# A change to a kernel

A Trainium2 kernel in raw Bass. Each change is traced through the code before it is run; then its result is given, and at the end why.

## The inputs

The reference program's inputs, by name, type and shape:

~~~text
x: float32 [16, 56, 256]
ctx_1024: float32 [16, 1500, 128]
mask_BxS2_bf1: bool [16, 1500]
L0_xattn_Wq: float32 [256, 2048]
L0_xattn_Wk: float32 [128, 1024]
L0_xattn_Wv: float32 [128, 1024]
L0_xattn_Wo: float32 [2048, 256]
L0_ffn_factors: float32 [8, 256, 256]
L0_ffn_bias: float32 [256]
L1_xattn_Wq: float32 [256, 2048]
L1_xattn_Wk: float32 [128, 2048]
L1_xattn_Wv: float32 [128, 2048]
L1_xattn_Wo: float32 [2048, 256]
L1_xattn_gq: float32 [128]
L1_xattn_gk: float32 [128]
L1_ffn_w_router: float32 [256, 16]
L1_ffn_we1: float32 [16, 256, 128]
L1_ffn_we3: float32 [16, 256, 128]
L1_ffn_we2: float32 [16, 128, 256]
L1_ffn_ws1: float32 [256, 512]
L1_ffn_ws3: float32 [256, 512]
L1_ffn_ws2: float32 [512, 256]
~~~

## The kernel

This version passes the check below. Parts that the changes do not touch are left out, as marked.

~~~python
import collections
import itertools
from collections import namedtuple
from contextlib import ExitStack
import concourse.bass as bass
from concourse import mybir
F32 = mybir.dt.float32
F32R = mybir.dt.float32r
BF16 = mybir.dt.bfloat16
U8 = mybir.dt.uint8
ALU = mybir.AluOpType
ACT = mybir.ActivationFunctionType
AX = mybir.AxisListType
B, QS, D = 16, 56, 256
S, C = 1500, 128
H, HD, G0 = 16, 128, 8
KT, NT = 125, 12
QW, HALF = H * QS, H * QS // 2
TT, NTT = 112, 8
KC = D // 128
RANK, E, HS = 8, 16, 512
NEXP = E + HS // 128
TOPK = 4
LN_EPS = 1e-5
RMS_EPS = 1e-5
MASKED = 32768.0
# ... lines 27 to 37 stand in the diff
    def add(kind, b):
        JOBS.append(Job(kind, b, made[kind, b]))
        made[kind, b] += 1
        return len(JOBS) - 1
    for b in range(B):
        for t in range(NT):
# ... lines 44 to 50 stand in the diff
    return COUNTS[kinds][n]
def job_at(kind, b, i):
    return JOBS.index(Job(kind, b, i))
def first_of(b, kind):
    return job_at(kind, b, 0)
def last_of(b, kinds):
    return max(n for t in range(NT) for n in STEP_JOBS.get((b, t), []) if JOBS[n].kind in kinds)
ORDER = [("S", 0, 0), ("S", 0, 1), ("S", 1, 0), ("S", 1, 1), ("D", 0, 0), ("D", 0, 1), ("-", 0, 0)]
ORDER += [("S", t, half) for t in range(2, NT) for half in range(2)]
assert len(ORDER) % 3 == 0
def need(eng, sem, value):
    if isinstance(value, int) and value <= 0:
        return
    eng.wait_ge(sem, value)
def layer_norm_vector(dve, m, s):
# ... lines 66 to 73 left out
    dve.reciprocal(m.rstd[:, :], m.std[:, :]).then_inc(s.ln_rstd, 1)
    dve.wait_ge(s.ln_rstd, 1)
    for j in range(NTT):
        dve.tensor_scalar(m.xn[:, j, :], m.x[:, j, :], m.meanvar[:, j, 0:1], m.rstd[:, j:j + 1],
                          ALU.subtract, ALU.mult).then_inc(s.xn, 1)
# ... lines 79 to 86 left out
PRE = [("fold", 0, i) for i in range(8)] + [("gram", 0, g) for g in range(NG)] + [("valid", 0, 0), ("turn", 0, 0), ("turn", 0, 1)]
# ... lines 88 to 96 left out
    kind, half, i = job
# ... lines 98 to 100 left out
def before_attention(nc, m, a, tag, sem):
# ... lines 102 to 104 left out
    with ExitStack() as ctx:
        sb = lambda n, sh, dt: ctx.enter_context(nc.sbuf_tensor(f"{tag}_{n}", sh, dt))
# ... lines 107 to 109 left out
        wkT0 = m.land[:, 0:G0 * C].rearrange("p (g c) -> p g c", c=C)
        nat = m.spare[0:KT, 0:NT * C].rearrange("p (t c) -> p t c", c=C)
        xn = m.xq[0:TT, :, :].rearrange("p (j a) c -> p j (a c)", a=2)
        wkT1 = sb("wkT1", [HD, H, C], F32)
        fold_hi, fold_lo = sb("fold_hi", [128, H, KC, C], F32R), sb("fold_lo", [128, H, KC, C], F32R)
# ... lines 115 to 117 left out
        msum = sb("msum", [KT, B], F32)
        masku = sb("masku", [KT, B, NT], U8)
        maskf = sb("maskf", [KT, B, NT], F32)
# ... lines 121 to 123 left out
        half_of = lambda half: slice(HALF * half, HALF * half + HALF)
        pair = lambda buf, i: buf[:, 2 * i:2 * i + 2, :, :].rearrange("p h k c -> p (h k c)")
        q_rows = lambda half, h: m.qs[:, 8 * half:8 * half + 8, h, :]
        q_first = m.qs[:, 0, :, :].rearrange("p h q -> p (h q)")
# ... lines 128 to 148 left out
        def _(act):
            def root(half):
                four = slice(4 * half, 4 * half + 4)
                act.wait_ge(s.ln_var, half + 1)
                act.activation(std[:, four], vareps[:, four], ACT.Sqrt).then_inc(s.ln_std, 1)
            for job in PRE_RING:
# ... lines 155 to 160 left out
                if job == ("q", 0, 6):
                    act.wait_ge(s.ld_land, 16)
                    act.activation(m.chi0[:, :], m.land[:, :], ACT.Copy).then_inc(s.ctx_hi, 1)
                if job == ("q", 1, 0):
                    act.wait_ge(s.on_act, copied(("q", 0, 14)))
                    act.wait_ge(s.on_dve, copied(("q", 0, 15)))
                    act.activation(m.qhi0[:, :], q_first, ACT.Copy).then_inc(s.q_hi, 1)
                if job == ("q", 1, 5):
                    act.wait_ge(s.ld_nat, 16)
                    act.wait_ge(s.ready, PRE_RING.index(("turn", 1, 1)) + 1)
                    act.activation(m.xq[:, :, :].bitcast(F32R), nat[:, :, :], ACT.Copy).then_inc(s.nat_hi, 1)
                if kind == "fold":
                    act.wait_ge(s.ready, n)
                    act.activation(pair(fold_hi, i), bank[:, :], ACT.Copy, scale=SCALE).then_inc(s.f_hi, 1)
                elif kind == "gram":
                    act.wait_ge(s.ready, n)
                    act.activation(m.norm_hi[:, 512 * i:512 * i + 512], bank[:, :], ACT.Copy).then_inc(s.g_hi, 1)
                elif kind == "turn":
                    act.wait_ge(s.ready, n)
                    act.activation(xhi[:, i, half_of(half)], bank[:, 0:HALF], ACT.Copy).then_inc(s.x_hi, 1)
                elif kind == "q" and copied_by(job) == "act":
                    act.wait_ge(s.ready, n)
                    act.activation(q_rows(half, i), bank[:, 0:HALF].rearrange("p (b q) -> p b q", q=QS), ACT.Copy).then_inc(s.on_act, 1)
        @block.gpsimd
        def _(pool):
            for i in range(NLOW):
                pool.wait_ge(s.ctx_hi, 1)
                cols = slice(S // NLOW * i, S // NLOW * (i + 1))
                pool.tensor_tensor(m.clo0[:, cols], m.land[:, cols], m.chi0[:, cols].bitcast(F32), ALU.subtract).then_inc(s.ctx_lo, 1)
# ... lines 190 to 192 left out
        def _(dve):
            def norm_sums(half):
# ... lines 195 to 200 left out
                four = slice(4 * half, 4 * half + 4)
                dve.wait_ge(s.ln_aggr, 4 * half + 4)
                dve.tensor_scalar(vareps[:, four], meanvar[:, four, 1], LN_EPS, None, ALU.add).then_inc(s.ln_var, 1)
            def norm_rows(half):
                four = slice(4 * half, 4 * half + 4)
                dve.wait_ge(s.ln_std, half + 1)
                dve.reciprocal(rstd[:, four], std[:, four]).then_inc(s.ln_rstd, 1)
                dve.wait_ge(s.ln_rstd, half + 1)
                for j in range(4 * half, 4 * half + 4):
                    if j >= 6:
                        dve.wait_ge(s.ready, PRE_RING.index(("turn", 0, 1)) + 1)
                    dve.tensor_scalar(xn[:, j % 6, :], m.x[:, j, :], meanvar[:, j, 0:1], rstd[:, j:j + 1],
                                      ALU.subtract, ALU.mult).then_inc(s.xn, 1)
            def side_job(job):
# ... lines 215 to 217 left out
                if kind == "M":
                    t, cols = i // 2, half_of(i % 2)
                    bias = m.mask_bias[:, 0, t:t + 1]
                    if t == 0:
                        dve.wait_ge(s.const, 4)
                        dve.tensor_scalar(m.top[:, cols], bank[0:KT, 0:HALF], bias, None, ALU.add).then_inc(s.side_dve, 1)
                    else:
                        dve.wait_ge(s.side_dve, n - 1)
                        dve.scalar_tensor_tensor(m.top[:, cols], bank[0:KT, 0:HALF], bias, m.top[:, cols], ALU.add, ALU.max).then_inc(s.side_dve, 1)
# ... lines 227 to 229 left out
            def make_shift():
                dve.wait_ge(s.side_dve, len(PRE_SIDE))
                dve.wait_ge(s.ld_const, 32)
                dve.tensor_tensor(m.shift0[:, :].rearrange("p (j c) -> p j c", c=TT),
                                  m.negmax[:, :].unsqueeze(2).to_broadcast([TT, QBLK, TT]),
                                  m.ident[0:TT, 0:TT].unsqueeze(1).to_broadcast([TT, QBLK, TT]),
                                  ALU.mult).then_inc(s.shift, 1)
            def twice_less_high():
                dve.wait_ge(s.nat_hi, 1)
                dve.scalar_tensor_tensor(m.xq[:, :, :], nat[:, :, :], 2.0, m.xq[:, :, :],
                                         ALU.mult, ALU.subtract).then_inc(s.xq, 1)
# ... lines 241 to 243 left out
            for job in PRE:
# ... lines 245 to 257 left out
                if job == ("gram", 0, 1):
                    dve.wait_ge(s.ld_mask, 16)
                    dve.tensor_scalar(m.mask_bias[:, :, :], masku[:, :, :], MASKED, -MASKED, ALU.mult, ALU.add).then_inc(s.const, 1)
# ... lines 261 to 270 left out
                if kind == "fold":
                    dve.wait_ge(s.f_hi, i + 1)
                    dve.scalar_tensor_tensor(pair(fold_lo, i), bank[:, :], SCALE, pair(fold_hi, i).bitcast(F32),
                                             ALU.mult, ALU.subtract).then_inc(s.on_dve, 1)
                elif kind == "gram":
                    dve.wait_ge(s.g_hi, i + 1)
                    cols = slice(512 * i, 512 * i + 512)
                    dve.tensor_tensor(m.norm_lo[:, cols], bank[:, :], m.norm_hi[:, cols].bitcast(F32),
                                      ALU.subtract).then_inc(s.on_dve, 1)
                elif kind == "valid":
                    dve.tensor_scalar(m.valid[:, :], bank[:, 0:B], 1.0, None, ALU.min).then_inc(s.on_dve, 1)
# ... lines 282 to 288 left out
        def _(pe):
# ... lines 290 to 306 left out
            for job in PRE:
# ... lines 308 to 327 left out
                elif kind == "valid":
                    pe.wait_ge(s.mcount, 2)
                    pe.wait_ge(s.const, 1)
                    last = pe.matmul(bank[:, 0:B], m.ones[0:KT, :], msum[:, :], start=True, stop=True)
# ... lines 332 to 340 left out
                    for kc in range(KC):
                        pe.matmul(bank[:, 0:HALF], fold_lo[:, i, kc, :], xhi[:, kc, half_of(half)], start=kc == 0, stop=False)
                        pe.matmul(bank[:, 0:HALF], fold_hi[:, i, kc, :], xlo[:, kc, half_of(half)], start=False, stop=False)
                        last = pe.matmul(bank[:, 0:HALF], fold_hi[:, i, kc, :], xhi[:, kc, half_of(half)],
                                         start=False, stop=kc == KC - 1)
                last.then_inc(s.ready, 1)
def batches(eng, body):
    for b in range(B):
        body(b, b % 2, b + 1 < B, b + 2 < B)
def tile_ahead(lag, b, t):
    if t + lag < NT:
        return [(b, t + lag)]
    return [(b + 1, t + lag - NT)] if b + 1 < B else []
# ... lines 354 to 360 stand in the diff
        sb = lambda n, sh, dt: ctx.enter_context(nc.sbuf_tensor(f"{tag}_{n}", sh, dt))
        psum = lambda n, sh: ctx.enter_context(nc.psum_tensor(f"{tag}_{n}", sh, F32))
        land = m.land
        chi = [m.chi0, sb("chi1", [C, S], F32R)]
        clo = [m.clo0, sb("clo1", [C, S], F32R)]
        nat = [m.spare[0:KT, 0:NT * C].rearrange("p (t c) -> p t c", c=C), sb("nat1", [KT, NT, C], F32)]
        xq = m.xq
        qhi = [m.qhi0, sb("qhi1", [C, QW], F32R)]
        qlo = [m.qlo0, sb("qlo1", [C, QW], F32R)]
        P = [sb(f"probs{i}", [KT, QW], F32) for i in range(NP)]
        acc = sb("acc", [KT, QW], F32)
        top, negmax = m.top, m.negmax
        shift = [m.shift0, sb("shift1", [TT, QW], F32R)]
        prod = [sb(f"prod{i}", [KT, 4, C], F32) for i in range(NPROD)]
# ... lines 375 to 381 stand in the diff
        block = ctx.enter_context(nc.Block())
        def bank_of(kind, t, half):
            return slots[:, ORDER.index((kind, t, half)) % 3, :]
        def wait_bank(pe, b, kind, t, half):
            at = ORDER.index((kind, t, half)) - 3
            while True:
                if at < 0:
                    b, at = b - 1, at + len(ORDER)
                if b < 0:
                    return
                kind, t, half = ORDER[at]
                if kind == "S" and b < B:
                    return pe.wait_ge(s.probs, 2 * (NT * b + t) + half + 1)
                if kind == "D" and b > 0:
                    return pe.wait_ge(s.den_out, 2 * b - 1 + half)
                at -= 3
        def side_done(eng, n):
            if JOBS[n].kind == "V":
                eng.wait_ge(s.side_act, number(n, "V"))
            else:
                eng.wait_ge(s.side_dve, number(n, "MTNA"))
        @block.sync
        def _(sp):
# ... lines 405 to 407 left out
            def load_nat(b):
                need(sp, s.pv, NT * (b - 1))
                need(sp, s.xq, b - 2)
                sp.dma_start(nat[b % 2][:, :, :], a.ctxN[b, :, :, :]).then_inc((s.ld_nat0, s.ld_nat1)[b % 2], 16)
            for b in range(1, B):
                load_nat(b)
                if b + 1 < B:
                    load_land(b + 1)
            sp.wait_ge(s.ctx_lo, NLOW * (B - 1))
            sp.dma_start(m.wvT[:, :, :], a.wvT0).then_inc(s.ld_wv, 16)
            sp.wait_ge(s.pv, NT * (B - 1))
            sp.wait_ge(s.side_pe, last_of(B - 2, "MTNA") + 1)
            sp.dma_start(m.vo[:, :, :], a.wo0).then_inc(s.ld_wo, 16)
        @block.scalar
        def _(act):
            def high_parts(b):
                need(act, s.ld_land, 16 * (b - 1))
                if b >= 2:
                    act.wait_ge(s.scores, 2 * NT * (b - 1))
                    act.wait_ge(s.side_pe, last_of(b - 2, "NA") + 1)
                act.activation(chi[b % 2][:, :], land[:, :], ACT.Copy).then_inc(s.ctx_hi, 1)
                act.activation(qhi[b % 2][:, :], m.qs[:, b, :, :].rearrange("p h q -> p (h q)"), ACT.Copy).then_inc(s.q_hi, 1)
            def nat_high(b):
                act.wait_ge((s.ld_nat0, s.ld_nat1)[b % 2], 16 * ((b + 1) // 2))
# ... lines 432 to 448 stand in the diff
                if t >= NP:
                    need(act, s.acc, (NT - 1) * b + max(1, t - NP))
                else:
                    need(act, s.acc, (NT - 1) * b + t + 1 - NP)
                for i in range(2):
                    act.wait_ge(s.scores, 2 * (NT * b + t) + i + 1)
                    act.activation(P[t % NP][:, HALF * i:HALF * i + HALF], bank_of("S", t, i)[0:KT, 0:HALF], ACT.Exp,
                                   bias=m.mask_bias[:, b, t:t + 1]).then_inc(s.probs, 1)
            def values_out(b):
                act.wait_ge(s.pv, NT * b + NT)
                dst = m.qs[:, b, :, :].rearrange("p (a h) q -> p a (h q)", a=2)
                act.activation(dst, psO[:, :, 0:HALF], ACT.Copy, scale=m.valid[:, b:b + 1]).then_inc(s.o_raw, 1)
# ... lines 461 to 467 stand in the diff
            for b in range(B):
                for t in range(NT):
                    if t == 1 and b > 0:
                        sums_out(b - 1)
                    if t == NT - 1 and b + 2 < B:
                        high_parts(b + 2)
                    for tile in tile_ahead(1, b, t):
                        exp(*tile)
                    for n in STEP_JOBS[b, t]:
                        if JOBS[n].kind == "A":
                            add_up(n)
                        if JOBS[n].kind == "V":
                            i = JOBS[n].i
                            act.wait_ge(s.side_pe, n + 1)
                            act.activation(m.vo[:, 2 * i:2 * i + 2, :], side[n % 3][:, :], ACT.Copy).then_inc(s.side_act, 1)
                values_out(b)
                norms_out(b)
                if b + 1 < B:
                    nat_high(b + 1)
            sums_out(B - 1)
        @block.gpsimd
        def _(pool):
            def context_low(b, i):
                pool.wait_ge(s.ctx_hi, b)
                cols = slice(S // NLOW * i, S // NLOW * (i + 1))
                pool.tensor_tensor(clo[b % 2][:, cols], land[:, cols], chi[b % 2][:, cols].bitcast(F32),
                                   ALU.subtract).then_inc(s.ctx_lo, 1)
            def query_low(b):
                pool.wait_ge(s.q_hi, b)
                if b >= 2:
                    pool.wait_ge(s.scores, 2 * NT * (b - 1))
                pool.tensor_tensor(qlo[b % 2][:, :], m.qs[:, b, :, :].rearrange("p h q -> p (h q)"),
                                   qhi[b % 2][:, :].bitcast(F32), ALU.subtract).then_inc(s.q_lo, 1)
            def add(b, t):
                pool.wait_ge(s.probs, 2 * (NT * b + t + 1))
                if t == 1:
                    need(pool, s.den, 2 * b)
                    pool.tensor_tensor(acc[:, :], P[0][:, :], P[1][:, :], ALU.add).then_inc(s.acc, 1)
                else:
                    pool.wait_ge(s.acc, (NT - 1) * b + t - 1)
                    pool.tensor_tensor(acc[:, :], acc[:, :], P[t % NP][:, :], ALU.add).then_inc(s.acc, 1)
            def halve(n):
# ... lines 510 to 532 stand in the diff
                        elif t == NLOW:
                            query_low(b + 1)
# ... lines 535 to 542 stand in the diff
                b, t, half = JOBS[n].b, JOBS[n].i // 2, JOBS[n].i % 2
                cols = slice(HALF * half, HALF * half + HALF)
                bank = side[n % 3][0:KT, 0:HALF]
                bias = m.mask_bias[:, b, t:t + 1]
                dve.wait_ge(s.side_pe, n + 1)
                if t == 0:
                    dve.tensor_scalar(top[:, cols], bank, bias, None, ALU.add).then_inc(s.side_dve, 1)
                else:
                    dve.wait_ge(s.side_dve, number(job_at("M", b, JOBS[n].i - 2), "MTNA"))
                    dve.scalar_tensor_tensor(top[:, cols], bank, bias, top[:, cols], ALU.add, ALU.max).then_inc(s.side_dve, 1)
            def turn_max(n):
                b, i = JOBS[n].b, JOBS[n].i
                dve.wait_ge(s.side_pe, n + 1)
# ... lines 556 to 558 left out
                if i == 1:
                    dve.wait_ge(s.side_dve, number(n, "MTNA"))
                    need(dve, s.scores, 2 * NT * (b - 1))
                    dve.tensor_tensor(shift[b % 2][:, :].rearrange("p (j c) -> p j c", c=TT),
                                      negmax[:, :].unsqueeze(2).to_broadcast([TT, QBLK, TT]),
                                      m.ident[0:TT, 0:TT].unsqueeze(1).to_broadcast([TT, QBLK, TT]),
                                      ALU.mult).then_inc(s.shift, 1)
            def twice_less_high(b):
                dve.wait_ge(s.nat_hi, b)
                dve.scalar_tensor_tensor(xq[:, :, :].bitcast(F32), nat[b % 2][:, :, :], 2.0, xq[:, :, :].bitcast(F32),
                                         ALU.mult, ALU.subtract).then_inc(s.xq, 1)
            def multiply(n):
                kind, b, i = JOBS[n]
                at = number(n, kind) - 1
                if n == first_of(b, "N"):
# ... lines 574 to 594 stand in the diff
                elif JOBS[n].kind == "T":
                    turn_max(n)
                elif JOBS[n].kind == "A":
                    multiply(n)
                elif JOBS[n].kind == "N":
                    multiply(n)
                    if JOBS[n].i >= LAG_N:
                        add_up(JOBS[n].b, JOBS[n].i - LAG_N)
            for b in range(B):
                for t in range(NT):
                    jobs = STEP_JOBS[b, t]
                    if t == 0 and b > 0:
                        if b + 1 < B:
# ... lines 608 to 618 stand in the diff
                if half == 0 and t == 0:
                    need(pe, s.ctx_lo, NLOW * b)
                    need(pe, s.q_lo, b)
                    need(pe, s.shift, b)
                wait_bank(pe, b, "S", t, half)
                keys = slice(KT * t, KT * t + KT)
                cols = slice(HALF * half, HALF * half + HALF)
                out = bank_of("S", t, half)[0:KT, 0:HALF]
                pe.matmul(out, clo[b % 2][:, keys], qhi[b % 2][:, cols], start=True, stop=False)
                pe.matmul(out, chi[b % 2][:, keys], qlo[b % 2][:, cols], start=False, stop=False)
                pe.matmul(out, chi[b % 2][:, keys], qhi[b % 2][:, cols], start=False, stop=False)
                pe.matmul(out, m.ones_r[:, :], shift[b % 2][:, cols], start=False, stop=True).then_inc(s.scores, 1)
            def values_half(b, t, half):
                if half == 0:
                    pe.wait_ge(s.probs, 2 * (NT * b + t + 1))
                    if t == 0:
                        need(pe, (s.ld_nat0, s.ld_nat1)[b % 2], 16 * ((b + 1) // 2))
                        need(pe, s.o_raw, b)
                cols = slice(HALF * half, HALF * half + HALF)
                last = pe.matmul(psO[:, half, 0:HALF], nat[b % 2][:, t, :], P[t % NP][:, cols], start=t == 0, stop=t == NT - 1)
                if half == 1:
                    last.then_inc(s.pv, 1)
            def sums(b):
                pe.wait_ge(s.acc, (NT - 1) * (b + 1))
                for half in range(2):
                    wait_bank(pe, b + 1, "D", 0, half)
                    pe.matmul(bank_of("D", 0, half)[:, 0:HALF], m.ones[0:KT, :], acc[:, HALF * half:HALF * half + HALF],
                              start=True, stop=True).then_inc(s.den, 1)
            def side_job(n):
                kind, b, i = JOBS[n]
# ... lines 649 to 654 left out
                        pe.wait_ge(s.ctx_hi, b)
                        pe.wait_ge(s.q_hi, b)
                    last = pe.matmul(bank[0:KT, 0:HALF], chi[b % 2][:, KT * t:KT * t + KT],
                                     qhi[b % 2][:, HALF * half:HALF * half + HALF], start=True, stop=True)
                elif kind == "T":
                    if i == 0:
                        side_done(pe, last_of(b - 1, "M"))
                    for c in range(4):
                        j = 4 * i + c
                        last = pe.transpose(bank[0:TT, KT * c:KT * c + KT], top[:, TT * j:TT * j + TT], m.ident[0:KT, 0:KT])
                elif kind == "V":
                    pe.wait_ge(s.ld_wv, 16)
                    pe.wait_ge(s.ld_wo, 16)
# ... lines 668 to 674 stand in the diff
                last.then_inc(s.side_pe, 1)
            for half in range(2):
                scores_half(0, 0, half)
            for b in range(B):
                for t in range(NT):
                    jobs = list(STEP_JOBS[b, t])
                    def side_jobs(count):
                        for n in jobs[:count]:
                            side_job(n)
                        del jobs[:count]
                    for half in range(2):
                        for tile in tile_ahead(1, b, t):
                            scores_half(*tile, half)
                        if half == 1 and t == 0 and b > 0:
                            sums(b - 1)
                        side_jobs(len(jobs) // (4 - half))
                    values_half(b, t, 0)
                    side_jobs(len(jobs) // 2)
                    values_half(b, t, 1)
                    side_jobs(len(jobs))
            sums(B - 1)
def second_attention(nc, m, a, tag, sem):
    s = semaphores(sem, tag, [
        "ld_land", "ld_nat0", "ld_nat1", "ctx_hi", "ctx_lo", "q_hi", "q_lo", "scores", "scaled", "probs", "pv", "acc",
        "den", "inv", "o_raw", "o_done", "fold_pe", "fold_act", "fold_dve", "y_pe", "y_act"])
    LAG, NP = 2, 3
    with ExitStack() as ctx:
        sb = lambda n, sh, dt: ctx.enter_context(nc.sbuf_tensor(f"{tag}_{n}", sh, dt))
        psum = lambda n, sh: ctx.enter_context(nc.psum_tensor(f"{tag}_{n}", sh, F32))
        land = m.land
        chi = [sb(f"chi{i}", [C, S], F32R) for i in range(2)]
        clo = [sb(f"clo{i}", [C, S], F32R) for i in range(2)]
        nat = [m.nat0, sb("nat1", [KT, NT, C], F32)]
        qhi = [sb(f"qhi{i}", [C, QW], F32R) for i in range(2)]
        qlo = [sb(f"qlo{i}", [C, QW], F32R) for i in range(2)]
        scaled = [sb(f"scaled{i}", [KT, QW], F32) for i in range(2)]
        P = [sb(f"probs{i}", [KT, QW], F32) for i in range(NP)]
        acc = sb("acc", [KT, QW], F32)
        inv = sb("inv", [C, 2, HALF], F32)
# ... lines 714 to 720 left out
        def _(sp):
# ... lines 722 to 724 left out
            def load_nat(b, par):
                need(sp, s.pv, NT * (b - 1))
# ... lines 727 to 735 left out
        def _(act):
            def high_parts(b, par):
                need(act, s.ld_land, 16 * b)
                need(act, s.scores, NT * (b - 1))
                act.activation(chi[par][:, :], land[:, :], ACT.Copy).then_inc(s.ctx_hi, 1)
                act.activation(qhi[par][:, :], m.qs[:, bass.ds(b, 1), :, :].rearrange("p o h q -> p (o h q)"),
                               ACT.Copy).then_inc(s.q_hi, 1)
            def exp(b, par, t):
                need(act, s.pv, NT * b + t + 1 - NP)
                if t >= NP:
                    need(act, s.acc, (NT - 1) * b + max(1, t - NP))
                else:
                    need(act, s.acc, (NT - 1) * b + t + 1 - NP)
                act.wait_ge(s.scaled, NT * b + t + 1)
                act.activation(P[t % NP][:, :], scaled[t % 2][:, :], ACT.Exp).then_inc(s.probs, 1)
            def values_out(b):
                act.wait_ge(s.pv, NT * b + NT)
                dst = m.qs[:, bass.ds(b, 1), :, :].rearrange("p o (a h) q -> p (o a) (h q)", a=2)
                act.activation(dst, psO[:, :, 0:HALF], ACT.Copy).then_inc(s.o_raw, 1)
# ... lines 755 to 763 left out
            def keep_fold(i):
                act.wait_ge(s.fold_pe, i + 1)
                act.activation(fold_rows(i), fold_bank(i), ACT.Copy).then_inc(s.fold_act, 1)
# ... lines 767 to 773 left out
            act.wait_ge(s.ctx_lo, B)
            for i in range(KC):
                act.wait_ge(s.y_pe, i + 1)
                act.activation(land[:, HALF * i:HALF * i + HALF], slots[:, 0, i, 0:HALF], ACT.Copy).then_inc(s.y_act, 1)
        @block.gpsimd
        def _(pool):
# ... lines 780 to 782 left out
            def add(b, par, t):
                pool.wait_ge(s.probs, NT * b + t + 1)
                if t == 1:
                    need(pool, s.den, b)
                    pool.tensor_tensor(acc[:, :], P[0][:, :], P[1][:, :], ALU.add).then_inc(s.acc, 1)
                else:
                    pool.wait_ge(s.acc, (NT - 1) * b + t - 1)
                    pool.tensor_tensor(acc[:, :], acc[:, :], P[t % NP][:, :], ALU.add).then_inc(s.acc, 1)
# ... lines 791 to 799 left out
        def _(dve):
            def scale_scores(b, par, t):
                dve.wait_ge(s.scores, NT * b + t + 1)
                need(dve, s.probs, NT * b + t - 1)
                src = slots[0:KT, t % 2, :, 0:HALF].rearrange("p a (h q) -> p a h q", q=QS)
                rk = m.rk[:, bass.ds(b, 1), t, :].rearrange("p o (a h) -> p (o a) h", a=2).unsqueeze(3)
                dve.tensor_tensor(scaled[t % 2][:, :].rearrange("p (a h q) -> p a h q", a=2, q=QS), src,
                                  rk.to_broadcast([KT, 2, H // 2, QS]), ALU.mult).then_inc(s.scaled, 1)
            def query_low(b, par):
                dve.wait_ge(s.q_hi, b + 1)
                dve.tensor_tensor(qlo[par][:, :], m.qs[:, bass.ds(b, 1), :, :].rearrange("p o h q -> p (o h q)"),
                                  qhi[par][:, :].bitcast(F32), ALU.subtract).then_inc(s.q_lo, 1)
            def invert(b):
                dve.wait_ge(s.den, b + 1)
                need(dve, s.o_done, 2 * b)
                for half in range(2):
                    dve.reciprocal(inv[:, half, :], norm_banks[:, half, 0:HALF]).then_inc(s.inv, 1)
            def normalise(b):
                dve.wait_ge(s.o_raw, b + 1)
                o = m.qs[:, bass.ds(b, 1), :, :].rearrange("p o (a h) q -> p (o a) (h q)", a=2)
                for half in range(2):
                    dve.wait_ge(s.inv, 2 * b + half + 1)
                    dve.tensor_tensor(o[:, half, :], inv[:, half, :], o[:, half, :], ALU.mult).then_inc(s.o_done, 1)
            def body(b, par, nxt, nxt2):
                start = isinstance(b, int) and b == 0
                for t in range(NT):
                    for bt, tt in tile_ahead(LAG, b, t):
                        scale_scores(bt, bt % 2, tt)
                    if t == 0 and not start:
                        invert(b - 1)
                    if t == 1 and not start:
                        normalise(b - 1)
# ... lines 832 to 844 left out
            invert(B - 1)
            normalise(B - 1)
        @block.tensor
        def _(pe):
            def scores_half(b, par, t, half):
# ... lines 850 to 854 left out
                keys = slice(KT * t, KT * t + KT)
                cols = slice(HALF * half, HALF * half + HALF)
                out = slots[0:KT, t % 2, half, 0:HALF]
                pe.matmul(out, clo[par][:, keys], qhi[par][:, cols], start=True, stop=False)
                pe.matmul(out, chi[par][:, keys], qlo[par][:, cols], start=False, stop=False)
                last = pe.matmul(out, chi[par][:, keys], qhi[par][:, cols], start=False, stop=True)
                if half == 1:
                    last.then_inc(s.scores, 1)
            def values_half(b, par, t, half):
                if half == 0:
                    pe.wait_ge(s.probs, NT * b + t + 1)
                    if t == 0:
                        need(pe, (s.ld_nat0, s.ld_nat1)[par], 8 * (b + par))
                        need(pe, s.o_raw, b)
# ... lines 869 to 871 left out
                cols = slice(HALF * half, HALF * half + HALF)
                last = pe.matmul(psO[:, half, 0:HALF], nat[par][:, t, :], P[t % NP][:, cols], start=t == 0, stop=t == NT - 1)
                if half == 1:
                    last.then_inc(s.pv, 1)
            def sums(b):
                pe.wait_ge(s.acc, (NT - 1) * (b + 1))
                need(pe, s.inv, 2 * b)
# ... lines 879 to 881 left out
                for half in range(2):
                    last = pe.matmul(norm_banks[:, half, 0:HALF], m.ones[0:KT, :], acc[:, HALF * half:HALF * half + HALF],
                                     start=True, stop=True)
                last.then_inc(s.den, 1)
# ... lines 886 to 902 left out
            def values_fold(i, heads):
                for h in heads:
                    last = pe.matmul(slots[:, 0, i, 0:HALF], m.vo[:, h, 128 * i:128 * i + 128], m.qs[:, 0:8, h, :], start=h == 0, stop=h == H - 1)
# ... lines 906 to 914 left out
            pe.wait_ge(s.scaled, NT * B)
            pe.wait_ge(s.o_done, B)
            values_fold(0, range(0, 4))
            sums(B - 1)
# ... lines 919 to 940 left out
def layer_norm_half_vector(dve, m, s, half):
# ... lines 942 to 947 left out
    four = slice(4 * half, 4 * half + 4)
# ... lines 949 to 951 left out
    dve.reciprocal(m.rstd[:, four], m.std[:, four]).then_inc(s.ln_rstd, 1)
    dve.wait_ge(s.ln_rstd, half + 1)
    for j in tiles:
        dve.tensor_scalar(m.xn[:, j, :], m.x[:, j, :], m.meanvar[:, j, 0:1], m.rstd[:, j:j + 1],
                          ALU.subtract, ALU.mult).then_inc(s.xn, 1)
def layer_norm_half_scalar(act, m, s, half):
    four = slice(4 * half, 4 * half + 4)
    act.wait_ge(s.ln_var, half + 1)
    act.activation(m.std[:, four], m.vareps[:, four], ACT.Sqrt).then_inc(s.ln_std, 1)
def between_layers(nc, m, a, tag, sem):
# ... lines 962 to 965 left out
    with ExitStack() as ctx:
        sb = lambda n, sh, dt: ctx.enter_context(nc.sbuf_tensor(f"{tag}_{n}", sh, dt))
# ... lines 968 to 973 left out
        wkT = sb("wkT", [HD, H, C], F32)
# ... lines 975 to 985 left out
        qs_of = lambda half, h: m.qs[:, 8 * half:8 * half + 8, h, :]
        wide = lambda bank: bank[:, 0:HALF].rearrange("p (b q) -> p b q", q=QS)
        @block.sync
        def _(sp):
            sp.dma_start(fac[:, :, :, :], a.factors).then_inc(s.ld_fac, 16)
            sp.dma_start(bias[:, :], a.bias.to_broadcast([TT, D])).then_inc(s.ld_bias, 16)
# ... lines 992 to 1001 left out
        def _(pool):
# ... lines 1003 to 1006 left out
            for half in range(2):
                pool.wait_ge(s1.xn, 4 * half + 4)
                four = m.x[:, 4 * half:4 * half + 4, :]
                pool.tensor_tensor(four, four, bias[:, :].unsqueeze(1).to_broadcast([TT, 4, D]), ALU.add).then_inc(s.bias, 1)
        @block.scalar
        def _(act):
# ... lines 1013 to 1015 left out
            def round_inverse(half):
                act.wait_ge(s.rinv, half + 1)
                act.wait_ge(s.zero, 4)
                act.activation(rhi[half][0:H, :], rinv[half][:, :], ACT.Copy).then_inc(s.r_hi, 1)
            act.activation(ident_r[:, :], m.ident[:, :], ACT.Copy).then_inc(s.ident_r, 1)
            for job in MID:
                kind, half, i = job
                cols = slice(HALF * half, HALF * half + HALF)
# ... lines 1024 to 1039 left out
                if kind == "y":
                    act.activation(yT[:, i, cols], bank[:, 0:HALF], ACT.Copy).then_inc(s.on_act, 1)
                elif kind in ("t1", "t2"):
                    act.activation(m.xnT[:, i, cols], bank[:, 0:HALF], ACT.Copy).then_inc(s.on_act, 1)
                elif kind == "q":
                    need(act, s.ms, H * half + i - 1)
                    act.activation(sq[i % 2][:, :], bank[:, 0:HALF], ACT.Square).then_inc(s.sq, 1)
                    act.activation(qs_of(half, i), wide(bank), ACT.Copy).then_inc(s.on_act, 1)
                else:
                    act.activation(qs_of(half, i), wide(bank), ACT.Copy).then_inc(s.on_act, 1)
        @block.vector
        def _(dve):
            def invert(half):
                dve.wait_ge(s.std, half + 1)
                dve.reciprocal(rinv[half][:, :], std[half][:, :]).then_inc(s.rinv, 1)
                dve.wait_ge(s.r_hi, half + 1)
                dve.wait_ge(s.zero, 4)
                dve.tensor_tensor(rlo[half][0:H, :], rinv[half][:, :], rhi[half][0:H, :].bitcast(F32), ALU.subtract).then_inc(s.r_lo, 1)
# ... lines 1058 to 1060 left out
            dve.tensor_scalar(gain[:, :], gains[:, 0:1], gains[:, 1:2], SCALE, ALU.mult, ALU.mult).then_inc(s.gain, 1)
            for job in RING:
# ... lines 1063 to 1065 left out
                if job == ("r", 0, 0):
                    invert(0)
                    dve.wait_ge(s.gain, 1)
                    dve.wait_ge(s.rk_std, 1)
                if job == ("r", 0, 12):
                    invert(1)
# ... lines 1072 to 1079 left out
                elif kind == "f":
                    dve.wait_ge(s.bias, half + 1)
                    two = m.x[:, 4 * half + 2 * i:4 * half + 2 * i + 2, :]
                    dve.scalar_tensor_tensor(two, bank[0:TT, :].rearrange("p (j d) -> p j d", d=D), float(RANK) ** -0.5, two,
                                             ALU.mult, ALU.add).then_inc(s.on_dve, 1)
# ... lines 1085 to 1088 left out
                else:
# ... lines 1090 to 1093 left out
                    dve.scalar_tensor_tensor(qn[i % 2][:, :].rearrange("p (b q) -> p b q", q=QS), wide(bank), gain[:, 0:1],
                                             qs_of(half, i), ALU.mult, ALU.mult).then_inc(s.on_dve, 1)
                    if half == 0:
                        dve.reciprocal(m.rk[:, i, :, :], m.rk[:, i, :, :]).then_inc(s.rk_inv, 1)
        @block.tensor
        def _(pe):
            for job in MID:
                kind, half, i = job
                cols = slice(HALF * half, HALF * half + HALF)
# ... lines 1103 to 1137 left out
                elif kind == "q":
# ... lines 1139 to 1141 left out
                    for kc in range(KC):
                        last = pe.matmul(bank[:, 0:HALF], wq[:, kc, HD * i:HD * i + HD], m.xnT[:, kc, cols],
                                         start=kc == 0, stop=kc == KC - 1)
                elif kind == "r":
                    pe.wait_ge(s.r_lo, half + 1)
                    pe.wait_ge(s.ident_r, 1)
                    one = ident_r[:, i:i + 1].to_broadcast([128, 128])
# ... lines 1149 to 1164 left out
def group_of(u):
    return next(g for g, (units, half) in enumerate(GROUPS) if u in units)
# ... lines 1167 to 1170 left out
def after_attention(nc, m, a, out, tag, sem):
    s = semaphores(sem, tag, LN_SEMAPHORES + ["ld_r", "ld_e", "pad", "o_pe", "o_dve", "y_pe", "y_act", "t_pe", "t_act", "x_hi", "x_lo",
                 "route", "logit", "exp", "best", "rest", "rt", "cw", "w_hi", "w_lo", "h1", "h3", "silu", "hid", "h_hi", "h_lo", "y", "add", "st_out"])
    with ExitStack() as ctx:
        sb = lambda n, sh, dt: ctx.enter_context(nc.sbuf_tensor(f"{tag}_{n}", sh, dt))
# ... lines 1176 to 1196 left out
        half_of = lambda half: slice(HALF * half, HALF * half + HALF)
# ... lines 1198 to 1206 left out
        def _(sp):
# ... lines 1208 to 1215 left out
            for half in range(2):
                for i in range(2):
                    sp.wait_ge(s.add, 4 * (len(GROUPS) - 2 + half) + 2 * i + 2)
                    tiles = slice(4 * half + 2 * i, 4 * half + 2 * i + 2)
# ... lines 1220 to 1222 left out
        def _(act):
            def weights_high(e):
# ... lines 1225 to 1227 left out
                act.activation(whi[e % NW][:, :], we[e % NWE][:, :], ACT.Copy).then_inc(s.w_hi, 1)
            def tokens_high(half):
                for kc in range(KC):
                    n = 2 * half + kc
                    act.wait_ge(s.t_pe, n + 1)
                    act.activation(m.xnT[:, kc, half_of(half)], bank_t(n)[:, 0:HALF], ACT.Copy).then_inc(s.t_act, 1)
                act.wait_ge(s.t_act, 2 * half + 2)
                act.activation(xhi[:, :, half_of(half)], m.xnT[:, :, half_of(half)], ACT.Copy).then_inc(s.x_hi, 1)
            def values_out(i):
                act.wait_ge(s.y_pe, i + 1)
                act.activation(yT[1][:, i, :], bank_y(i)[:, 0:HALF], ACT.Copy).then_inc(s.y_act, 1)
# ... lines 1239 to 1242 left out
            def hidden_high(u):
# ... lines 1244 to 1246 left out
                act.activation(hhi[u % NPART][:, :], hid[u % NHID][:, :], ACT.Copy).then_inc(s.h_hi, 1)
# ... lines 1248 to 1294 left out
        def _(dve):
# ... lines 1296 to 1301 left out
            def hidden(u):
# ... lines 1303 to 1305 left out
                dve.tensor_tensor(hid[u % NHID][:, :], bank_h3(u)[:, 0:HALF], silu[u % 2][:, :], ALU.mult).then_inc(s.hid, 1)
# ... lines 1307 to 1312 left out
            def add_rows(g, i):
# ... lines 1314 to 1317 left out
                for j in range(2 * i, 2 * i + 2):
                    weight = 1.0 / (TOPK + 1.0) if e < SHARED else cw[:, 4 * half + j, e - SHARED:e - SHARED + 1]
                    row = m.x[:, 4 * half + j, :]
                    dve.scalar_tensor_tensor(row, bank_out(half, j), weight, row, ALU.mult, ALU.add).then_inc(s.add, 1)
            def norm_sums(half):
# ... lines 1323 to 1328 left out
                four = slice(4 * half, 4 * half + 4)
                dve.wait_ge(s.ln_aggr, 4 * half + 4)
                dve.tensor_scalar(m.vareps[:, four], m.meanvar[:, four, 1], LN_EPS, None, ALU.add).then_inc(s.ln_var, 1)
            def norm_rows(half):
                four = slice(4 * half, 4 * half + 4)
                dve.wait_ge(s.ln_std, half + 1)
                dve.reciprocal(m.rstd[:, four], m.std[:, four]).then_inc(s.ln_rstd, 1)
                dve.wait_ge(s.ln_rstd, half + 1)
                for j in range(4 * half, 4 * half + 4):
                    dve.tensor_scalar(m.xn[:, j, :], m.x[:, j, :], m.meanvar[:, j, 0:1], m.rstd[:, j:j + 1],
                                      ALU.subtract, ALU.mult).then_inc(s.xn, 1)
            def logits():
# ... lines 1341 to 1344 left out
                dve.tensor_tensor(lsub[:, :, :], lg, lmax[:, :].unsqueeze(2).to_broadcast([TT, NTT, E]),
# ... lines 1346 to 1356 left out
            def weights():
# ... lines 1358 to 1362 left out
                dve.reciprocal(rtop[:, :], top[:, :]).then_inc(s.rt, 1)
                dve.wait_ge(s.rt, 3)
                dve.scalar_tensor_tensor(cw[:, :, :], sel[:, :, :], TOPK / (TOPK + 1.0),
                                         rtop[:, :].unsqueeze(2).to_broadcast([TT, NTT, E]), ALU.mult, ALU.mult).then_inc(s.cw, 1)
# ... lines 1367 to 1403 left out
        def _(pe):
            def gates(u):
# ... lines 1406 to 1409 left out
                for which, bank, made, free in ((0, bank_h1(u), s.h1, s.silu), (1, bank_h3(u), s.h3, s.hid)):
                    need(pe, free, u - 1)
                    for kc in range(KC):
                        rows = slice(256 * which + 128 * kc, 256 * which + 128 * kc + 128)
# ... lines 1414 to 1416 left out
                    last.then_inc(made, 1)
            def rows_out(g):
# ... lines 1419 to 1423 left out
                for j in range(4):
                    tokens = slice(TT * j, TT * j + TT)
# ... lines 1426 to 1436 left out
            for kind, i in SEQ:
# ... lines 1438 to 1441 left out
                elif kind == "o":
# ... lines 1443 to 1445 left out
                    for c in range(4):
                        at = TT * (2 * (i % 2) + c // 2)
                        last = pe.transpose(bank_o(i)[0:TT, 128 * c:128 * c + 128], yT[half][:, c % 2, at:at + TT], m.ident[:, :])
                    last.then_inc(s.o_pe, 1)
                elif kind == "y":
                    for h in range(H):
                        last = pe.matmul(bank_y(i)[:, 0:HALF], m.vo[:, h, 128 * i:128 * i + 128], m.qs[:, 8:16, h, :],
# ... lines 1453 to 1473 left out
def build(nc, a, out):
    with ExitStack() as ctx:
        sb = lambda n, sh, dt: ctx.enter_context(nc.sbuf_tensor(n, sh, dt))
        sem = lambda n: ctx.enter_context(nc.semaphore(n))
        m = Buffers()
        m.qs = sb("qs", [128, B, H, QS], F32)
        m.rk = sb("rk", [KT, B, NT, H], F32)
# ... lines 1481 to 1494 left out
        m.land = kept.enter_context(nc.sbuf_tensor("land", [C, S], F32))
        m.vo = m.spare[:, :].rearrange("p (h d) -> p h d", d=D)
        m.wvT = m.land[:, 0:G0 * C].rearrange("p (g c) -> p g c", c=C)
        with ExitStack() as only:
            for_first = lambda n, sh, dt: only.enter_context(nc.sbuf_tensor(n, sh, dt))
            m.ones_r = for_first("ones_r", [TT, KT], F32R)
            m.mask_bias = for_first("mask_bias", [KT, B, NT], F32)
            m.valid = for_first("valid", [128, B], F32)
            m.norm_hi = for_first("norm_hi", [C, NG * 512], F32R)
            m.norm_lo = for_first("norm_lo", [C, NG * 512], F32R)
            m.chi0, m.clo0 = for_first("chi0", [C, S], F32R), for_first("clo0", [C, S], F32R)
            m.qhi0, m.qlo0 = for_first("qhi0", [C, QW], F32R), for_first("qlo0", [C, QW], F32R)
            m.top, m.negmax = for_first("top", [KT, QW], F32), for_first("negmax", [TT, QBLK], F32)
            m.shift0 = for_first("shift0", [TT, QW], F32R)
            m.xq = for_first("xq", [KT, NT, C], F32)
            before_attention(nc, m, a, "pre", sem)
            first_attention(nc, m, a, "l0", sem)
        with ExitStack() as early:
            m.wvT1 = early.enter_context(nc.sbuf_tensor("wvT1", [HD, H, C], F32))
            m.nat0 = early.enter_context(nc.sbuf_tensor("nat0", [KT, NT, C], F32))
# ... lines 1515 to 1558 left out
~~~

## The check

Each version is built for the chip and then run in the instruction-level simulator with its race detector on. The run must end, and the outputs must be finite and agree with the reference within bounds. A version can fail by a data race, a semaphore race, a deadlock, NaN or inf, wrong values, a read of memory that it has not written, or a refusal by the build. The simulator fills memory that was never written with NaN and refuses most reads of bytes that still belong to an earlier tile. The race detector takes semaphore waits and drains, with what follows from them, as order. Queue order serves between TensorE's matmuls and transposes, except in the row-tile case below; on another engine it does not order a compute instruction's write after an earlier compute instruction's read, whatever the distance. It also counts as data races, when nothing orders them, two engines on one PSUM bank and 32-partition quadrant, reads included; two matmuls from different row tiles of one tiling mode into one bank and quadrant; and two Pool instructions in which different Q7 cores both read or both write the same 16 partitions, the cores being counted from each operand's start partition. A wait on an engine's compute instruction covers its earlier compute instructions. Most reads of SBUF or PSUM bytes last written under another tensor's name are refused, padding included.

## Change 1, to the kernel above

~~~diff
--- before.py
+++ after.py
@@ -27,11 +27,12 @@
 SCALE = float(HD) ** -0.5
 QBLK = 8
 NG = 4
-DVE_G = 3
 NPROD, NPROD_ACT, LAG_N, NLOW = 4, 2, 3, 4
-NBLK = NT * DVE_G
+BLOCKS_N = [(t, g) for t in range(NT) for g in range(3 - t % 2)]
+BLOCKS_A = [(t, g) for t in range(NT) for g in range(3 - t % 2, NG)]
+NBLK, NBLK_A = len(BLOCKS_N), len(BLOCKS_A)
 Job = namedtuple("Job", "kind b i")
-STEPS = ["MNMNM", "MNAMNMN", "NMNAMNNM", "NMANMNM", "NMNAMNNM", "NMNAMNM", "ANMNNMN", "NNMANMN", "NAMNNMA", "NTANTNN", "ANNA", ""]
+STEPS = ["MNMNM", "MNAMNMN", "NMNAMNAM", "NMANMAM", "NMNAMNAM", "NMNAMNM", "ANMNAMN", "NAMNAMN", "NAMNNMA", "NTANTNA", "ANNA", ""]
 JOBS, STEP_JOBS = [], {}
 def plan():
     made = collections.Counter()
@@ -44,7 +45,7 @@
             STEP_JOBS[b, t] = [add(kind, b + 1 if kind in "MT" else b) for kind in STEPS[t] if kind in "NA" or b + 1 < B]
             if b == B - 1 and 3 <= t < 3 + G0:
                 STEP_JOBS[b, t].append(add("V", b))
-    assert all(made[kind, b] == (n if kind in "NA" or b > 0 else 0) for b in range(B) for kind, n in zip("MTNA", (2 * NT, 2, NBLK, NT)))
+    assert all(made[kind, b] == (n if kind in "NA" or b > 0 else 0) for b in range(B) for kind, n in zip("MTNA", (2 * NT, 2, NBLK, NBLK_A)))
 plan()
 COUNTS = {kinds: list(itertools.accumulate(job.kind in kinds for job in JOBS)) for kinds in ("N", "A", "V", "MTNA")}
 def number(n, kinds):
@@ -354,7 +355,7 @@
 def first_attention(nc, m, a, tag, sem):
     s = semaphores(sem, tag, [
         "ld_land", "ld_nat0", "ld_nat1", "ctx_hi", "ctx_lo", "q_hi", "q_lo", "nat_hi", "xq", "shift",
-        "scores", "probs", "pv", "acc", "den", "den_out", "neg", "inv", "o_raw", "o_done",
+        "scores", "probs", "pv", "acc", "den", "den_out", "inv", "o_raw", "o_done",
         "ld_wv", "ld_wo", "side_pe", "side_dve", "side_act", "half_sum", "sum_dve", "sum_act", "rk_pre"])
     NP = 3
     with ExitStack() as ctx:
@@ -375,7 +376,6 @@
         prod_act = [sb(f"prod_act{i}", [KT, 4, C], F32) for i in range(NPROD_ACT)]
         msq = sb("msq", [KT, NT, H], F32)
         den = sb("den", [C, 2, HALF], F32)
-        neg = sb("neg", [C, 1], F32)
         side = [psum(f"side{i}", [128, 512]) for i in range(3)]
         slots = psum("slots", [128, 3, 512])
         psO = psum("psO", [128, 2, 512])
@@ -432,17 +432,17 @@
                 act.wait_ge(s.side_dve, number(last_of(b - 1, "NA"), "MTNA"))
                 act.activation(xq[:, :, :].bitcast(F32R), nat[b % 2][:, :, :], ACT.Copy).then_inc(s.nat_hi, 1)
             def add_up(n):
-                b, t, at = JOBS[n].b, JOBS[n].i, number(n, "A") - 1
+                b, (t, g), at = JOBS[n].b, BLOCKS_A[JOBS[n].i], number(n, "A") - 1
                 act.wait_ge(s.side_dve, number(n, "MTNA"))
-                if t == 0:
+                if JOBS[n].i == 0:
                     need(act, s.rk_pre, b)
                 for c in range(4):
                     whole = prod_act[at % NPROD_ACT][:, c, :]
-                    last = act.activation(whole, whole, ACT.Copy, accum_out=msq[:, t, 12 + c:13 + c])
+                    last = act.activation(whole, whole, ACT.Copy, accum_out=msq[:, t, 4 * g + c:4 * g + c + 1])
                 last.then_inc(s.sum_act, 1)
             def norms_out(b):
                 act.wait_ge(s.sum_dve, NBLK * (b + 1))
-                act.wait_ge(s.sum_act, NT * (b + 1))
+                act.wait_ge(s.sum_act, NBLK_A * (b + 1))
                 act.activation(m.rk[:, b, :, :], msq[:, :, :], ACT.Copy, bias=RMS_EPS, scale=1.0 / HD).then_inc(s.rk_pre, 1)
             def exp(b, t):
                 need(act, s.pv, NT * b + t + 1 - NP)
@@ -461,7 +461,7 @@
             def sums_out(b):
                 for half in range(2):
                     act.wait_ge(s.den, 2 * b + half + 1)
-                    need(act, s.o_done, 4 * b)
+                    need(act, s.o_done, 2 * b)
                     act.activation(den[:, half, :], bank_of("D", 0, half)[:, 0:HALF], ACT.Copy).then_inc(s.den_out, 1)
             exp(0, 0)
             high_parts(1)
@@ -510,23 +510,17 @@
                 buf = prod[(number(n, "N") - 1) % NPROD]
                 pool.wait_ge(s.side_dve, number(n, "MTNA"))
                 pool.tensor_tensor(buf[:, :, 0:C // 2], buf[:, :, 0:C // 2], buf[:, :, C // 2:C], ALU.add).then_inc(s.half_sum, 1)
-            def normalise(b, i):
+            def normalise(b, half):
                 pool.wait_ge(s.o_raw, b + 1)
-                pool.wait_ge(s.den_out, 2 * b + i // 2 + 1)
-                cols = slice(HALF // 2 * i, HALF // 2 * (i + 1))
-                o = m.qs[:, b, :, :].rearrange("p h q -> p (h q)")[:, cols]
-                part = den[:, :, :].rearrange("p a c -> p (a c)")[:, cols]
-                pool.tensor_tensor(part, part, neg[:, :].to_broadcast([C, HALF // 2]), ALU.pow).then_inc(s.inv, 1)
-                pool.wait_ge(s.inv, 4 * b + i + 1)
-                pool.tensor_tensor(o, o, part, ALU.mult).then_inc(s.o_done, 1)
-            pool.memset(neg[:, :], -1.0).then_inc(s.neg, 1)
-            pool.wait_ge(s.neg, 1)
+                pool.wait_ge(s.inv, QBLK * b + 4 * half + 4)
+                o = m.qs[:, b, :, :].rearrange("p (a h) q -> p a (h q)", a=2)[:, half, :]
+                pool.tensor_tensor(o, o, den[:, half, :], ALU.mult).then_inc(s.o_done, 1)
             for b in range(B):
                 for t in range(NT):
                     if t > 0:
                         add(b, t)
-                    if b > 0 and 6 <= t < 10:
-                        normalise(b - 1, t - 6)
+                    if b > 0 and t in (7, 11):
+                        normalise(b - 1, t // 11)
                     if b + 1 < B:
                         if t < NLOW:
                             context_low(b + 1, t)
@@ -535,8 +529,8 @@
                     for n in STEP_JOBS[b, t]:
                         if JOBS[n].kind == "N":
                             halve(n)
-            for i in range(4):
-                normalise(B - 1, i)
+            for half in range(2):
+                normalise(B - 1, half)
         @block.vector
         def _(dve):
             def keep_max(n):
@@ -574,21 +568,25 @@
                     need(dve, s.xq, b)
                 if kind == "N":
                     need(dve, s.sum_dve, at + 1 - NPROD)
-                    to, t = prod[at % NPROD], i // DVE_G
+                    to, (t, g) = prod[at % NPROD], BLOCKS_N[i]
                 else:
                     need(dve, s.sum_act, at + 1 - NPROD_ACT)
-                    to, t = prod_act[at % NPROD_ACT], i
+                    to, (t, g) = prod_act[at % NPROD_ACT], BLOCKS_A[i]
                 dve.wait_ge(s.side_pe, n + 1)
                 bank = side[n % 3][0:KT, :].rearrange("p (h c) -> p h c", c=C)
                 xt = xq[:, t, :].bitcast(F32)
                 dve.tensor_tensor(to[:, :, :], bank, xt.unsqueeze(1).to_broadcast([KT, 4, C]),
                                   ALU.mult).then_inc(s.side_dve, 1)
             def add_up(b, i):
-                t, g, at = i // DVE_G, i % DVE_G, NBLK * b + i
+                (t, g), at = BLOCKS_N[i], NBLK * b + i
                 if i == 0:
                     need(dve, s.rk_pre, b)
                 dve.wait_ge(s.half_sum, at + 1)
                 dve.tensor_reduce(msq[:, t, 4 * g:4 * g + 4], prod[at % NPROD][:, :, 0:C // 2], AX.X, ALU.add).then_inc(s.sum_dve, 1)
+            def invert(b, j):
+                dve.wait_ge(s.den_out, 2 * b + j // 4 + 1)
+                part = den[:, j // 4, TT * (j % 4):TT * (j % 4) + TT]
+                dve.reciprocal(part, part).then_inc(s.inv, 1)
             def side_job(n):
                 if JOBS[n].kind == "M":
                     keep_max(n)
@@ -608,11 +606,17 @@
                             side_job(jobs[0])
                             jobs = jobs[1:]
                         twice_less_high(b)
-                    for n in jobs:
+                    for at, n in enumerate(jobs):
                         side_job(n)
+                        if at == 3 and b > 0 and 2 <= t < 2 + QBLK:
+                            invert(b - 1, t - 2)
+                    if b == B - 1 and 2 <= t < 2 + QBLK and len(jobs) < 4:
+                        invert(b - 1, t - 2)
                     if t == NT - 1:
                         for i in range(NBLK - LAG_N, NBLK):
                             add_up(b, i)
+            for j in range(QBLK):
+                invert(B - 1, j)
         @block.tensor
         def _(pe):
             def scores_half(b, t, half):
@@ -668,7 +672,7 @@
                     for c in range(2):
                         last = pe.matmul(bank[:, D * c:D * c + D], m.wvT[:, i, :], m.vo[:, 2 * i + c, :], start=True, stop=True)
                 else:
-                    t, g = (i // DVE_G, i % DVE_G) if kind == "N" else (i, DVE_G)
+                    t, g = (BLOCKS_N if kind == "N" else BLOCKS_A)[i]
                     keys, cols = slice(KT * t, KT * t + KT), slice(512 * g, 512 * g + 512)
                     pe.matmul(bank[0:KT, :], chi[b % 2][:, keys], m.norm_lo[:, cols], start=True, stop=False)
                     last = pe.matmul(bank[0:KT, :], chi[b % 2][:, keys], m.norm_hi[:, cols], start=False, stop=True)
~~~

### Trace

1. Hunks in order.
   - Constants: `DVE_G` goes. `BLOCKS_N`, `BLOCKS_A` and `NBLK_A` arrive, `NBLK` is redefined, and `STEPS` is rearranged.
   - Assert: the A count becomes `NBLK_A`.
   - Semaphore list: "neg" goes. Tensor `neg` goes.
   - ACT `add_up`: indices (t, g), `accum_out` into `msq` at 4g+c, `rk_pre` guard on i == 0.
   - `norms_out`: `sum_act` threshold changes.
   - `sums_out`: `o_done` threshold goes from 4b to 2b.
   - Pool: `normalise` loses pow, works on halves, waits on `inv`, and runs at t = 7 and 11. The memset and the `neg` wait go.
   - DVE: `multiply` and `add_up` take the new tables. `invert` is added, with its calls.
   - PE: norm jobs take (t, g) from the tables.

2. Job counts. `range(3 - t % 2)` gives 3 blocks on even t and 2 on odd t: 6*3 + 6*2 = 30 for N. A gets 6*1 + 6*2 = 18. `STEPS` by step: N is 2,3,3,2,3,3,3,3,3,3,2,0 = 30. A is 0,1,2,2,2,1,2,2,2,2,2,0 = 18. M is six threes and three twos = 24, and T is 2. The assert holds for every b, with M and T at zero for b = 0. Every (t, g) is in exactly one table.

3. Does `msq` get each column once, for the right heads? PE multiplies by `slice(512 * g, 512 * g + 512)`, heads 4g to 4g+3. DVE writes `msq[:, t, 4 * g:4 * g + 4]`, and ACT writes `4 * g + c:4 * g + c + 1`. At t = 1, DVE fills 0 to 7 and ACT fills 8 to 15; at t = 0 the split is 0 to 11 and 12 to 15. All 16 are written, with no overlap. PE, DVE and ACT read the same tables with the same i, so they agree on t.

4. Reuse of `msq` across batches. `norms_out(b)` waits `sum_dve` 30(b+1) and `sum_act` 18(b+1), which are exact totals. The next batch's first writes wait for `rk_pre` b: DVE at i == 0, and ACT at `JOBS[n].i == 0`. The old guard was t == 0; a guard on t would also fit the first block only, as BLOCKS_A[0] = (0, 3). Later writes in each queue follow that wait.

5. Rings. For N: multiply i of batch b waits `sum_dve` at-3. By then DVE has issued `add_up` through i-4, a count of 30b+i-3, which equals the threshold. At i = 0 the previous batch's tail loop over 27, 28, 29 has brought the count to 30b. For A: at waits `sum_act` at-1, so A number at-2 has been summed, and ACT's increment follows all four of its activations. `prod_act[at % 2]` is then free.

6. Can the two-deep A ring now deadlock, with two As in most steps? No step has three, so at-2 always lies in an earlier step. Take step 7 "NAMNAMN": its As need sums of step 6's. ACT does those after `exp(7)`, which needs both halves of scores(7), issued by PE inside step 6. Before scores half 1 of step 6, PE issues 7//4 = 1 side job. Its bank can hang only on a job of step 5, provided the bank wait is the usual three back (lines 649 to 654 are left out). Step 5's A needs sums of step 4. The chain steps back each time and ends at step 1 of batch 0. `values_half(7, 0)` needs probs(7), which ACT makes in its step 6 before those sums. No loop.

7. N chain through Pool: DVE at N i waits for `half_sum` of i-3. No step has over three Ns, so i-3 is in an earlier step. Pool's halves in that step follow `add(b, t)`, whose probs come one ACT step earlier. The chain is satisfiable, including the tail at t = 11, which needs step 10's halves.

8. Does `invert` run exactly eight times a batch? It fires at `at == 3` for t = 2 to 9, j = 0 to 7. For b < 15 those steps have 7 or more jobs. For b = 15, M and T vanish. Step 2 is NNANA, five jobs. Step 3 is NANA plus V, five. Step 5 is NNAN plus V, five. Steps 6 to 9 have six each. So `at == 3` is always met and the `len(jobs) < 4` branch never adds a second one. The loop after the batches inverts batch 15. The `jobs[1:]` cut affects t = 0 only. `inv` is 8(b+1) after batch b.

9. Ranges. HALF = 448 = 4*112, so `TT * (j % 4)` tiles each half of `den` exactly, ending at 448. `normalise` half uses `(a h) q` with a = 2, giving 448 columns that match `den[:, half, :]`. It waits `QBLK * b + 4 * half + 4`: 8b+4 after j = 3, and 8b+8 after j = 7. `t // 11` is 0 at 7 and 1 at 11.

10. Order on `den`. ACT writes a half and increments `den_out`. DVE waits `2 * b + j // 4 + 1`, the right half. Reciprocal in place touches the same elements. Pool waits on `inv`, then reads. ACT's next write, `sums_out(b)`, waits `o_done` 2b, which is both halves of batch b-1. Pool's second half had waited for inv 8(b-1)+8, so DVE's accesses are ordered too. Both ACT halves of the write sit behind this. Removing pow takes `neg`, its memset and both `s.neg` waits together; no printed line still names them.

11. Progress of the new waits. ACT at (b, 1) needs o_done 2(b-1), made by Pool at (b-1, 11). Pool there needs DVE's j = 7 at (b-1, 9), and DVE needs `den_out` from ACT at (b-1, 1). At (b-1, 11) Pool runs `add` first, so the acc needed by PE's `sums` is not held by it. Pool at step 7 needs j = 3 from DVE's step 5, whose own N waits reach Pool only up to step 4. DVE's j = 0 at step 2 needs ACT's step 1, before exp(2); that needs PE's sums in step 0. ACT reaches step 1 without an A, as step 0 has none. At the end, `sums_out(15)` needs o_done 30, made at (15, 11); DVE then inverts, and Pool finishes. No cycle.

12. Order on `qs` and `xq`. `normalise` waits `o_raw` b+1, so ACT's write of that batch is done. `query_low` touches another batch's slice. The first A of a batch comes in step 1, after the first N with its `xq` wait. `last_of(b, "NA")` is still in step 10, so `nat_high` and `high_parts` remain behind the last reader.

13. Legality. Reciprocal is a DVE op on fp32 SBUF, with input and output at partition 0. Pool's multiply is SBUF only, all operands starting at partition 0, so its cores keep to their own partitions. SBUF use shrinks. T jobs at step 9 follow the last M at step 8; M and T order is unchanged. Denominators were inverted before too, so no new division by zero arises. Whether an unseen line names `DVE_G` cannot be read here.

14. Weighing: every count, ring and wait closes. The riskiest new access is DVE's in-place reciprocal on `den` between ACT's write and Pool's read. It is closed by `dve.wait_ge(s.den_out, 2 * b + j // 4 + 1)`, by Pool's `inv` wait, and by `need(act, s.o_done, 2 * b)`. The forecast is a pass.

Verdict before the run: it passes the check (chance of passing: 91 in 100).

### Result

The version passed the check. It also gave the right result on a Trainium2 chip.

## Why change 1 passed

A near version deadlocked:

~~~text
DeadlockException: Deadlock detected!
simulate(): machine quiescent with 44 timeline(s) still parked — deadlock:
  core 0 I-10957: parked on SemWait { wait: SyncWait { sync_type: semaphore, id: 145, ant_name: Some("l0_den_out"), wait_mode: sem_ge_imm, wait_value: Some(3), wait_reg: None }, receive_overhead_ns: 29 }
  core 0 I-10
~~~

From that version to this one:

~~~diff
--- before.py
+++ after.py
@@ -511,8 +511,15 @@
                 pool.wait_ge(s.side_dve, number(n, "MTNA"))
                 pool.tensor_tensor(buf[:, :, 0:C // 2], buf[:, :, 0:C // 2], buf[:, :, C // 2:C], ALU.add).then_inc(s.half_sum, 1)
+            def normalise(b, half):
+                pool.wait_ge(s.o_raw, b + 1)
+                pool.wait_ge(s.inv, QBLK * b + 4 * half + 4)
+                o = m.qs[:, b, :, :].rearrange("p (a h) q -> p a (h q)", a=2)[:, half, :]
+                pool.tensor_tensor(o, o, den[:, half, :], ALU.mult).then_inc(s.o_done, 1)
             for b in range(B):
                 for t in range(NT):
                     if t > 0:
                         add(b, t)
+                    if b > 0 and t in (7, 11):
+                        normalise(b - 1, t // 11)
                     if b + 1 < B:
                         if t < NLOW:
@@ -523,4 +530,6 @@
                         if JOBS[n].kind == "N":
                             halve(n)
+            for half in range(2):
+                normalise(B - 1, half)
         @block.vector
         def _(dve):
~~~

The easiest place to break is the ring of waits around the single buffer `den`. ACT may overwrite it only after `need(act, s.o_done, 2 * b)`. DVE inverts it after `den_out`. Pool multiplies after `inv` and makes `o_done`. In `first_attention`, Pool's `normalise` is the only printed source of `o_done`, and its `then_inc(s.o_done, 1)` closes the ring.

The near version has no `normalise` and no call at `t in (7, 11)`. There `sums_out(0)` passes, because `need` skips 0, and brings `den_out` to 2. `sums_out(1)` then needs `o_done` 2, which nothing makes. So `den_out` never reaches 3, and the message shows `l0_den_out` parked at 3. Two printed waits ask for that value: `invert(1, 0)` on DVE (2 * 1 + 0 + 1), and PE's `wait_bank` before the scores of (2, 2), half 0 (2 * 2 - 1 + 0). The message does not name the engine. The matching ACT wait is likely among the timelines cut off.

In the passing version Pool runs `normalise(b - 1, 0)` at t = 7 and half 1 at t = 11. The two halves of batch 0 are thus counted at b = 1, before ACT asks for 2 at (2, 1). Each Pool call waits for `inv` 8b + 4 or 8b + 8, which DVE reaches by steps 5 and 9 of the next batch (for batch 15, in the loop after the batches), so no wait points forward. For the last batch `sums_out(15)` needs 30, reached at (15, 11).

The rule comes from the code: a threshold needs increments that do not depend on the wait itself or on what the waiting engine issues after it.

The trace in hindsight. The forecast was right. Step 11 decided it: it follows `o_done` from Pool at (b-1, 11) to ACT at (b, 1), and the last value, 30, recounts. Step 10 supplies the memory order on `den`, and step 8 the eight inversions a batch. The 30, 18 and 24 of step 2 also recount. One detail of step 10 is false: it speaks of both `s.neg` waits, but the diff removes one wait, `pool.wait_ge(s.neg, 1)`, and the memset's `then_inc(s.neg, 1)`. The forecast does not rest on it. Step 6 rested on a guess, flagged as such, about the bank wait in left-out lines. The pass settles that doubt for this run, and also step 13's doubt whether an unseen line still names `DVE_G`.

To carry over. When a change splits the reuse of one buffer among three engines, follow the semaphore that frees the buffer round the whole ring, and check that its increments for batch b-1 are issued before, and without needing, the wait that batch b puts on them.
